# A change to a kernel

A Trainium2 kernel in raw Bass. Each change is traced through the code before it is run; then its result is given, and at the end why.

## The inputs

From the reference program:

~~~python
kernel_name = 'mk_seq_postln_d1_jaxref_r4_c2d5fe'
~~~

The reference program's inputs, by name, type and shape:

~~~text
L0_attn_x: float32 [16, 512, 256]
L0_attn_Wq: float32 [256, 256]
L0_attn_Wk: float32 [256, 256]
L0_attn_Wv: float32 [256, 256]
L0_attn_Wo: float32 [256, 256]
L0_ffn_k0: bool [512, 1024]
L0_ffn_k1: bool [1024, 1024]
L0_ffn_k2: bool [1024, 256]
L0_ffn_s0: float32 []
L0_ffn_s1: float32 []
L0_ffn_s2: float32 []
~~~

## The kernel

This version passes the check below. Parts that the changes do not touch are left out, as marked.

~~~python
from contextlib import ExitStack
import numpy as np
import concourse.bass as bass
from concourse import mybir
from concourse.alu_op_type import AluOpType as ALU
ACT = mybir.ActivationFunctionType
F32 = mybir.dt.float32
F16 = mybir.dt.float16
F32R = mybir.dt.float32r
U8 = mybir.dt.uint8
P = 128
B, T, D = 16, 512, 256
H = 16
DH = D // H
C = T // P
G = D // P
PAIRS = P // (2 * DH)
F = 1024
FT = F // P
PHI_EPS = 1e-6
LN_EPS = 1e-5
CLAMP = 18.0
X_SCALE = 2.0 ** 11
H1_SCALE = 2.0 ** 6
H2_SCALE = 2.0 ** -4
ATT_JOBS = 14
COMBOS = 4
STACK_IN = 16 * 3 * PAIRS * COMBOS
FFN_JOBS = 22
CONST_IN = 4 * 16
class Tally:
    def __init__(self, sem, per_sequence):
        self.sem, self.per = sem, per_sequence
    def at(self, b, n):
        return b * self.per + n
def layer_kernel(nc, x, x_t, wq_t, wk_t, wv_t, wo_t, k0, k1, k2, s_in, causal_in, blocks_in, ident_in, out):
    x_rows = x.rearrange("b (c p) d -> b p c d", p=P)
    out_rows = out.rearrange("b (c p) d -> b p c d", p=P)
    xt_rows = x_t.rearrange("b (g p) t -> b p g t", p=P)
    ctx = ExitStack()
    with ctx:
        def sb(name, shape, dt=F32):
            return ctx.enter_context(nc.sbuf_tensor(name, shape, dt))
        def sem(name):
            return ctx.enter_context(nc.semaphore(name))
        def tally(name, per):
            return Tally(sem(name), per)
        wq, wk, wv, wo = (sb(n, [P, G, D]) for n in ("wq", "wk", "wv", "wo"))
        causal = sb("causal", [P, P])
        blocks = sb("blocks", [P, P])
        ident = sb("ident", [P, P])
        ident16 = sb("ident16", [P, P], F16)
        w0 = sb("w0", [P, G, F], F16)
        w1 = sb("w1", [P, FT, F], F16)
        w2 = sb("w2", [P, FT, D], F16)
        s_raw = sb("s_raw", [P, 3])
        s_neg = sb("s_neg", [P, 3])
        s_sign = sb("s_sign", [P, 3])
        s_abs = sb("s_abs", [P, 3])
        c0 = sb("c0", [P, 1])
        c1 = sb("c1", [P, 2])
        out_scale = sb("out_scale", [P, 2])
        phi_eps = sb("phi_eps", [P, 1])
        consts = sb("consts", [P, 2])
        xt_sb = sb("xt_sb", [P, G, T])
        x_sb = sb("x_sb", [P, C, D])
        soft = sb("soft", [P, 2, T])
        qf = sb("qf", [P, G, T])
        kf = sb("kf", [P, G, T])
        k_parts = sb("k_parts", [P, 2, G, T], F32R)
        q_parts = sb("q_parts", [P, 2, G, T], F32R)
        k_stack = sb("k_stack", [P, G, PAIRS, T], F32R)
        q_stack = sb("q_stack", [P, G, PAIRS, 2, T], F32R)
        zc = sb("zc", [P, G, T])
        vpad = sb("vpad", [P, C, H // 2, 4 * DH])
        k_tok = sb("k_tok", [P, C - 1, D])
        s_sb = sb("s_sb", [P, 4, 4, P])
        kv_sb = sb("kv_sb", [P, G, P])
        den = sb("den", [P, G, T])
        attn = sb("attn", [P, G, P])
        r1 = sb("r1", [P, C, D])
        st1 = sb("st1", [P, 7])
        mv1 = sb("mv1", [P, C, 2])
        rs1 = sb("rs1", [P, C, 2])
        x1 = sb("x1", [P, C, D])
        x1h = sb("x1h", [P, C, D], F16)
        x1l = sb("x1l", [P, C, D], F16)
        x1_keep = sb("x1_keep", [P, C, D])
        x1t = sb("x1t", [P, 2, G, T], F16)
        h1 = sb("h1", [P, 2, FT, T], F16)
        h2 = sb("h2", [P, 2, FT, T], F16)
        raw = h2[:].bitcast(U8).rearrange("p h m t -> p (h m t)")
        k0_raw = raw[:, 0:2 * G * F].rearrange("p (g n) -> p g n", n=F)
        k1_raw = raw[:, 2 * G * F:(2 * G + FT) * F].rearrange("p (g n) -> p g n", n=F)
        k2_raw = raw[:, (2 * G + FT) * F:(2 * G + FT) * F + FT * D].rearrange("p (g n) -> p g n", n=D)
        y = sb("y", [P, C, D])
        st2 = sb("st2", [P, 7])
        mv2 = sb("mv2", [P, C, 2])
        rs2 = sb("rs2", [P, C, 2])
        def bank(name):
            return ctx.enter_context(nc.psum_tensor(name, [P, 512], F32))
        ffn_ps = [bank("ffn_ps0"), bank("ffn_ps1")]
        att_ps = [bank("att_ps0"), bank("att_ps1")]
# ... lines 104 to 109 left out
        wk_in, wq_in, wvo_in = sem("wk_in"), sem("wq_in"), sem("wvo_in")
        const_in, k0_in, k1_in, k2_in = sem("const_in"), sem("k0_in"), sem("k1_in"), sem("k2_in")
        scal = sem("scal")
        lnc_ready = sem("lnc_ready")
        zeroed = sem("zeroed")
        w0_ready, w12_ready = sem("w0_ready"), sem("w12_ready")
        xt_in = tally("xt_in", 16)
        x_in = [tally(f"x_in{c}", 16) for c in range(C)]
        y_out = [tally(f"y_out{c}", 16) for c in range(C)]
        att_full = tally("att_full", ATT_JOBS)
        clamped = tally("clamped", 4)
        exped = tally("exped", 4)
        logged = tally("logged", 4)
        feat = tally("feat", 4)
        scanned = tally("scanned", G)
        high_part = tally("high_part", 2 * G)
        low_part = tally("low_part", 2 * G)
        stack_in = [tally(f"stack_in{g}", STACK_IN) for g in range(G)]
        qz_ready = tally("qz_ready", G)
        v_ready = tally("v_ready", C)
        kt_ready = tally("kt_ready", C - 1)
        s_full = tally("s_full", 4 * C)
        s_done = tally("s_done", 4 * C)
        num_full = tally("num_full", C)
        kv_full = tally("kv_full", C - 1)
        kv_ready = tally("kv_ready", C - 1)
        den_ready = tally("den_ready", G)
        rden_ready = tally("rden_ready", C)
        attn_ready = tally("attn_ready", C)
        ln1_sum = tally("ln1_sum", C)
        ln1_step = tally("ln1_step", 2 * C)
        ln1_stat = tally("ln1_stat", 2 * C)
        x1_ready = tally("x1_ready", C)
        x1h_ready = tally("x1h_ready", C)
        x1l_ready = tally("x1l_ready", C)
        ffn_full = tally("ffn_full", FFN_JOBS)
        x1_kept = tally("x1_kept", 1)
        x1t_ready = [tally(f"x1t_ready{i}", 1) for i in range(2)]
        high_ready = tally("high_ready", 2 * FT)
        low_ready = tally("low_ready", 2 * FT)
        ln2_sum = tally("ln2_sum", C)
        ln2_step = tally("ln2_step", 2 * C)
        ln2_stat = tally("ln2_stat", 2 * C)
        y_ready = tally("y_ready", C)
        print("SBUF left", nc.sbuf_bytes_remaining)
        block = ctx.enter_context(nc.Block())
        @block.sync
        def _(sp):
            def load_x(b):
                sp.dma_start(xt_sb[:], xt_rows[b]).then_inc(xt_in.sem, 16)
            def stack(b):
                for of_q in range(2):
                    for g in range(G):
                        sp.wait_ge(high_part.sem, high_part.at(b, 2 * of_q + g + 1))
                        sp.wait_ge(low_part.sem, low_part.at(b, 2 * of_q + g + 1))
                        for i, a in ((i, a) for i in range(COMBOS) for a in range(PAIRS)):
                            to, of = 2 * DH * i, 2 * DH * a
                            if not of_q:
                                sp.dma_start(k_stack[to:to + 2 * DH, g, a, :].bitcast(F32),
                                             k_parts[of:of + 2 * DH, i % 2, g, :].bitcast(F32)).then_inc(stack_in[g].sem, 16)
                                continue
                            for par in range(2):
                                head = slice(of + DH * par, of + DH * (par + 1))
                                sp.dma_start(q_stack[to + DH * par:to + DH * (par + 1), g, a, par, :].bitcast(F32),
                                             q_parts[head, i // 2, g, :].bitcast(F32)).then_inc(stack_in[g].sem, 16)
            def load_rows(b, c):
                sp.dma_start(x_sb[:, c, :], x_rows[b, :, c, :]).then_inc(x_in[c].sem, 16)
            def reload(b):
                sp.wait_ge(att_full.sem, att_full.at(b - 1, 6))
                load_x(b)
                for c in range(C):
                    sp.wait_ge(ln1_sum.sem, ln1_sum.at(b - 1, c + 1))
                    load_rows(b, c)
            def store(f):
                for c in range(C):
                    sp.wait_ge(y_ready.sem, y_ready.at(f, c + 1))
                    sp.dma_start(out_rows[f, :, c, :], y[:, c, :]).then_inc(y_out[c].sem, 16)
            sp.dma_start(wk[:], wk_t.rearrange("(g p) n -> p g n", p=P)).then_inc(wk_in, 16)
            load_x(0)
            sp.dma_start(wq[:], wq_t.rearrange("(g p) n -> p g n", p=P)).then_inc(wq_in, 16)
            sp.dma_start(wv[:], wv_t.rearrange("(g p) n -> p g n", p=P)).then_inc(wvo_in, 16)
            sp.dma_start(wo[:], wo_t.rearrange("(g p) n -> p g n", p=P)).then_inc(wvo_in, 16)
            for c in range(C):
                load_rows(0, c)
            sp.dma_start(k0_raw, k0.rearrange("(g p) n -> p g n", p=P)).then_inc(k0_in, 16)
            sp.dma_start(k1_raw, k1.rearrange("(g p) n -> p g n", p=P)).then_inc(k1_in, 16)
            sp.dma_start(k2_raw, k2.rearrange("(g p) n -> p g n", p=P)).then_inc(k2_in, 16)
            sp.wait_ge(zeroed, 2)
            stack(0)
            reload(1)
            with sp.Fori(0, B - 2) as f:
                stack(f + 1)
                reload(f + 2)
                store(f)
            stack(B - 1)
            store(B - 2)
            store(B - 1)
            for c in range(C):
                sp.wait_ge(y_out[c].sem, y_out[c].at(B, 16))
        @block.tensor
        def _(pe):
            def att_bank(b, n, first=False):
                if n >= 12:
                    pe.wait_ge(ln1_sum.sem, ln1_sum.at(b, n - 11))
                elif n >= 10:
                    pe.wait_ge(den_ready.sem, den_ready.at(b, n - 9))
                elif n >= 8:
                    pe.wait_ge(kt_ready.sem, kt_ready.at(b, n - 6))
                elif n >= 6:
                    pe.wait_ge(v_ready.sem, v_ready.at(b, 2 * (n - 5)))
                elif n >= 2:
                    pe.wait_ge(feat.sem, feat.at(b, n - 1))
                elif not first:
                    pe.wait_ge(ln1_sum.sem, ln1_sum.at(b - 1, C - 1 + n))
                return att_ps[n % 2]
            def hidden1_bank(f, m):
                if m < 2:
                    pe.wait_ge(x1t_ready[m].sem, x1t_ready[m].at(f, 1))
                elif m < 4:
                    pe.wait_ge(s_done.sem, s_done.at(f, 4 * C + 2))
                else:
                    pe.wait_ge(low_ready.sem, low_ready.at(f, m - 3))
                return h1_ps[m % 4]
            def ffn_bank(f, n):
                if n >= 4 + 2 * FT:
                    pe.wait_ge(ln2_sum.sem, ln2_sum.at(f, C + n - 3 - 2 * FT))
                elif n >= 4 + FT:
                    pe.wait_ge(low_ready.sem, low_ready.at(f, n - 3))
                elif n >= 2 + FT:
                    pe.wait_ge(low_ready.sem, low_ready.at(f, n - 5))
                else:
                    pe.wait_ge(ln2_sum.sem, ln2_sum.at(f, C - 1 + n))
                return ffn_ps[n % 2]
            def project(b, n, w, g, first=False):
                ps = att_bank(b, n, first)
                for d in range(G):
                    mm = pe.matmul(ps[:], w[:, d, g * P:(g + 1) * P], xt_sb[:, d, :],
                                   start=(d == 0), stop=(d == G - 1))
                mm.then_inc(att_full.sem, 1)
            def project_v(b, half):
                ps = att_bank(b, 4 + half)
                for i in range(2):
                    c = 2 * half + i
                    for d in range(G):
                        mm = pe.matmul(ps[:, i * D:(i + 1) * D], xt_sb[:, d, c * P:(c + 1) * P], wv[:, d, :],
                                       start=(d == 0), stop=(d == G - 1))
                mm.then_inc(att_full.sem, 1)
            def transpose_k(b, n, chunks):
                ps = att_bank(b, n)
                pe.wait_ge(feat.sem, feat.at(b, 2))
                for i, c in enumerate(chunks):
                    for g in range(G):
                        mm = pe.transpose(ps[:, i * D + g * P:i * D + (g + 1) * P],
                                          kf[:, g, c * P:(c + 1) * P], ident[:])
                mm.then_inc(att_full.sem, 1)
            def scores(b, f, c, job):
                n = c * 4 + job
                if n >= 2:
                    pe.wait_ge(s_done.sem, s_done.at(b, n + 1))
                elif f is not None:
                    pe.wait_ge(low_ready.sem, low_ready.at(f, FT - 1 + n))
                g = job // 2
                if c == 0:
                    pe.wait_ge(stack_in[g].sem, stack_in[g].at(b, STACK_IN))
                for i in range(2):
                    a = 2 * (job % 2) + i
                    mm = pe.matmul(s_ps[job % 2][:, i * 2 * P:(i + 1) * 2 * P],
                                   k_stack[:, g, a, c * P:(c + 1) * P],
                                   q_stack[:, g, a, :, c * P:(c + 1) * P], start=True, stop=True)
                mm.then_inc(s_full.sem, 1)
            def denominator(b, n, g):
                ps = att_bank(b, n)
                pe.wait_ge(qz_ready.sem, qz_ready.at(b, g + 1))
                pe.matmul(ps[:], blocks[:], zc[:, g, :], start=True, stop=True).then_inc(att_full.sem, 1)
            def weigh(b, c):
                if c > 0:
                    pe.wait_ge(kv_ready.sem, kv_ready.at(b, c))
                    for g in range(G):
                        pe.matmul(num_v[:, g, :], kv_sb[:, g, :], qf[:, g, c * P:(c + 1) * P],
                                  start=(g == 0), stop=False, skip_group_check=True)
                pe.wait_ge(v_ready.sem, v_ready.at(b, c + 1))
                pe.wait_ge(s_done.sem, s_done.at(b, 4 * (c + 1) + 2))
# ... lines 292 to 309 left out
            def project_out(b, c):
                ps = att_bank(b, 10 + c)
                pe.wait_ge(attn_ready.sem, attn_ready.at(b, c + 1))
                for g in range(G):
                    mm = pe.matmul(ps[:, 0:D], attn[:, g, :], wo[:, g, :],
                                   start=(g == 0), stop=(g == G - 1))
                mm.then_inc(att_full.sem, 1)
            def transpose_x1(f, half):
                ps = ffn_bank(f, half)[:].bitcast(F16).rearrange("p (c h g t) -> p c h g t", c=2, h=2, g=G)
                pe.wait_ge(x1l_ready.sem, x1l_ready.at(f, 2 * half + 2))
                for i in range(2):
                    for h, part in enumerate((x1h, x1l)):
                        for g in range(G):
                            mm = pe.transpose(ps[:, i, h, g, :],
                                              part[:, 2 * half + i, g * P:(g + 1) * P], ident16[:])
                mm.then_inc(ffn_full.sem, 1)
            def hidden1(f, m):
                ps = hidden1_bank(f, m)
                if m == 0:
                    pe.wait_ge(x1t_ready[0].sem, x1t_ready[0].at(f, 1))
                    pe.wait_ge(x1t_ready[1].sem, x1t_ready[1].at(f, 1))
                for d in range(G):
                    for h in range(2):
                        mm = pe.matmul(ps[:], w0[:, d, m * P:(m + 1) * P], x1t[:, h, d, :],
                                       start=(d == 0 and h == 0), stop=(d == G - 1 and h == 1))
                mm.then_inc(ffn_full.sem, 1)
            def hidden2(f, m, start=0, stop=FT):
                ps = ffn_ps[m % 2]
                if start == 0:
                    ffn_bank(f, 2 + FT + m)
                for d in range(start, stop):
                    if m == 0:
                        pe.wait_ge(low_ready.sem, low_ready.at(f, d + 1))
                    for h in range(2):
                        mm = pe.matmul(ps[:], w1[:, d, m * P:(m + 1) * P], h1[:, h, d, :],
                                       start=(d == 0 and h == 0), stop=(d == FT - 1 and h == 1))
                if stop == FT:
                    mm.then_inc(ffn_full.sem, 1)
            def ffn_out(f, c):
                ps = ffn_bank(f, 2 + 2 * FT + c)
                for d in range(FT):
                    if c == 0:
                        pe.wait_ge(low_ready.sem, low_ready.at(f, FT + d + 1))
                    for h in range(2):
                        mm = pe.matmul(ps[:, 0:D], h2[:, h, d, c * P:(c + 1) * P], w2[:, d, :],
                                       start=(d == 0 and h == 0), stop=(d == FT - 1 and h == 1))
                mm.then_inc(ffn_full.sem, 1)
            def step(b, f):
# ... lines 358 to 402 left out
                for c in range(C):
# ... lines 404 to 415 left out
                    if ffn:
                        hidden2(f, 4 + c, 6, FT)
                    if ffn and c == C - 1:
                        ffn_out(f, 0)
                    if att:
                        project_out(b, c)
                if ffn:
                    ffn_out(f, 1)
                    ffn_out(f, 2)
                    ffn_out(f, 3)
            pe.wait_ge(wvo_in, 32)
            pe.wait_ge(wk_in, 16)
            pe.wait_ge(wq_in, 16)
            pe.wait_ge(const_in, CONST_IN)
            pe.wait_ge(zeroed, 2)
            step(0, None)
            pe.wait_ge(scal, 8)
            pe.wait_ge(w0_ready, 2 + G)
            pe.wait_ge(w12_ready, 2 * FT)
            with pe.Fori(0, B - 1) as f:
                step(f + 1, f)
            step(None, B - 1)
        @block.scalar
        def _(act):
            def exp_log(b, n):
                s = soft[:, n % 2, :]
                act.wait_ge(clamped.sem, clamped.at(b, n + 1))
                act.activation(s, s, ACT.Exp).then_inc(exped.sem, 1)
                act.wait_ge(exped.sem, exped.at(b, n + 1))
                act.activation(s, s, ACT.Ln, bias=1.0).then_inc(logged.sem, 1)
            def high_features(b, n):
                act.wait_ge(feat.sem, feat.at(b, n + 1))
                to, of = ((k_parts, kf), (q_parts, qf))[n // 2]
                act.activation(to[:, 0, n % 2, :], of[:, n % 2, :], ACT.Copy).then_inc(high_part.sem, 1)
            def pad_v(b, half):
                act.wait_ge(att_full.sem, att_full.at(b, 4 + half + 1))
                for i in range(2):
                    c = 2 * half + i
                    to = vpad[:, c, :, :].rearrange("p a (q e) -> p a q e", e=DH)[:, :, 0:4:3, :]
                    of = att_ps[half][:, i * D:(i + 1) * D].rearrange("p (a q e) -> p a q e", q=2, e=DH)
                    act.activation(to, of, ACT.Copy).then_inc(v_ready.sem, 1)
            def keep_k(b, n, chunks):
                act.wait_ge(att_full.sem, att_full.at(b, n + 1))
                for i, c in enumerate(chunks):
                    act.activation(k_tok[:, c, :], att_ps[n % 2][:, i * D:(i + 1) * D],
                                   ACT.Copy).then_inc(kt_ready.sem, 1)
            def denominator(b, g):
                act.wait_ge(att_full.sem, att_full.at(b, 9 + g))
                act.activation(den[:, g, :], att_ps[g][:], ACT.Identity, bias=phi_eps[:]).then_inc(den_ready.sem, 1)
            def high_x1(b, c):
                act.wait_ge(x1_ready.sem, x1_ready.at(b, c + 1))
                act.activation(x1h[:, c, :], x1[:, c, :], ACT.Copy, scale=X_SCALE).then_inc(x1h_ready.sem, 1)
            def keep_x1(f):
                act.wait_ge(x1_ready.sem, x1_ready.at(f, C))
                act.wait_ge(ln2_sum.sem, ln2_sum.at(f, C))
                act.activation(x1_keep[:], x1[:], ACT.Copy).then_inc(x1_kept.sem, 1)
            def keep_x1t(f):
                act.wait_ge(ffn_full.sem, ffn_full.at(f, 1))
                act.activation(x1t[:, :, :, 0:2 * P].rearrange("p h g (c t) -> p c (h g) t", c=2),
                               ffn_ps[0][:].bitcast(F16).rearrange("p (c h t) -> p c h t", c=2, h=2 * G),
                               ACT.Copy).then_inc(x1t_ready[0].sem, 1)
            def high(f, layer, m):
                n = layer * FT + m
                act.wait_ge(ffn_full.sem, ffn_full.at(f, 2 + n + 1))
                to, of = ((h1, h1_ps[m % 4]), (h2, ffn_ps[m % 2]))[layer]
                act.activation(to[:, 0, m, :], of[:], ACT.Relu).then_inc(high_ready.sem, 1)
            def step(b, f, prepare=lambda: None):
                att, ffn = b is not None, f is not None
                if att:
                    exp_log(b, 0)
                if ffn:
                    keep_x1t(f)
                if att:
                    exp_log(b, 1)
                    high_features(b, 0)
                if ffn:
                    high(f, 0, 0)
                if att:
                    exp_log(b, 2)
                    high_features(b, 1)
                if ffn:
                    high(f, 0, 1)
                    high(f, 0, 2)
                if att:
                    exp_log(b, 3)
                    high_features(b, 2)
                if ffn:
                    high(f, 0, 3)
                if att:
                    high_features(b, 3)
                    pad_v(b, 0)
                if ffn:
                    high(f, 0, 4)
                    high(f, 0, 5)
                if att:
                    pad_v(b, 1)
                if ffn:
                    high(f, 0, 6)
                    high(f, 0, 7)
                    keep_x1(f)
                    high(f, 1, 0)
                if att:
                    keep_k(b, 6, (0, 1))
                    keep_k(b, 7, (2,))
                if ffn:
                    high(f, 1, 1)
                if att:
                    denominator(b, 0)
                    denominator(b, 1)
                if ffn:
                    high(f, 1, 2)
                    high(f, 1, 3)
                prepare()
                for c in range(C):
                    if att and c > 0:
                        high_x1(b, c - 1)
                    if ffn:
                        high(f, 1, 4 + c)
                if att:
                    high_x1(b, C - 1)
            def signs():
                act.wait_ge(scal, 6)
                act.wait_ge(k1_in, 16)
                act.wait_ge(k2_in, 16)
                for d in range(FT):
                    act.activation(w1[:, d, :], k1_raw[:, d, :], ACT.Identity, bias=c1[:, 1:2],
                                   scale=c1[:, 0:1]).then_inc(w12_ready, 1)
                for d in range(FT):
                    act.activation(w2[:, d, :], k2_raw[:, d, :], ACT.Copy, bias=-1.0,
                                   scale=2.0).then_inc(w12_ready, 1)
            act.dma_start(causal[:], causal_in).then_inc(const_in, 16)
            act.dma_start(blocks[:], blocks_in).then_inc(const_in, 16)
            act.dma_start(ident[:], ident_in).then_inc(const_in, 16)
            act.dma_start(s_raw[:], s_in).then_inc(const_in, 16)
            act.sem_inc(x1_kept.sem, 1)
            act.sem_inc(ln2_sum.sem, C)
            for c in range(C):
                act.sem_inc(y_out[c].sem, 16)
            act.preload_act_table_set("natural_log_exp_and_others")
            act.wait_ge(scal, 1)
            step(0, None, signs)
            with act.Fori(0, B - 1) as f:
                step(f + 1, f)
            step(None, B - 1)
        @block.vector
        def _(dve):
            def clamp(b, n):
                dve.wait_ge(att_full.sem, att_full.at(b, n + 1))
                dve.tensor_scalar(soft[:, n % 2, :], att_ps[n % 2][:], CLAMP, None,
                                  ALU.min).then_inc(clamped.sem, 1)
            def features(b, n):
                dve.wait_ge(logged.sem, logged.at(b, n + 1))
                to = (kf, qf)[n // 2][:, n % 2, :]
                dve.scalar_tensor_tensor(out=to, in0=soft[:, n % 2, :], scalar=PHI_EPS,
                                         in1=att_ps[n % 2][:], op0=ALU.add, op1=ALU.max).then_inc(feat.sem, 1)
            def prefix(b, g):
                dve.wait_ge(feat.sem, feat.at(b, g + 1))
                dve.tensor_tensor_scan(out=zc[:, g, :], data0=kf[:, g, :], data1=kf[:, g, :], initial=0.0,
                                       op0=ALU.add, op1=ALU.bypass).then_inc(scanned.sem, 1)
            def mask_scores(b, c, job):
                n = c * 4 + job
                dve.wait_ge(s_full.sem, s_full.at(b, n + 1))
                dve.tensor_tensor(s_sb[:, job, :, :], s_ps[job % 2][:].rearrange("p (h t) -> p h t", t=P),
                                  causal[:].unsqueeze(1).to_broadcast([P, 4, P]),
                                  ALU.mult).then_inc(s_done.sem, 1)
            def invert(b, c):
                dve.wait_ge(den_ready.sem, den_ready.at(b, G))
                dve.reciprocal(den[:, :, c * P:(c + 1) * P],
                               den[:, :, c * P:(c + 1) * P]).then_inc(rden_ready.sem, 1)
            def divide(b, c):
                dve.wait_ge(rden_ready.sem, rden_ready.at(b, c + 1))
                dve.wait_ge(num_full.sem, num_full.at(b, c + 1))
                dve.tensor_tensor(attn[:], num_v, den[:, :, c * P:(c + 1) * P], ALU.mult).then_inc(attn_ready.sem, 1)
            def keep_state(b, c):
                dve.wait_ge(kv_full.sem, kv_full.at(b, c + 1))
                dve.tensor_tensor(kv_sb[:], kv_v, blocks[:].unsqueeze(1).to_broadcast([P, G, P]),
                                  ALU.mult).then_inc(kv_ready.sem, 1)
            def statistics(b, c, r, st, mv, step_):
                dve.bn_stats(st[:, 0:6], r[:, c, :]).then_inc(step_.sem, 1)
                dve.wait_ge(step_.sem, step_.at(b, 2 * c + 1))
                dve.tensor_copy(st[:, 6:7], st[:, 0:1])
                dve.bn_aggr(mv[:, c, :], st[:, 0:6]).then_inc(step_.sem, 1)
            def norm1(b, c):
                n = 10 + c
                dve.wait_ge(att_full.sem, att_full.at(b, n + 1))
                dve.wait_ge(x_in[c].sem, x_in[c].at(b, 16))
                dve.tensor_tensor(r1[:, c, :], att_ps[n % 2][:, 0:D], x_sb[:, c, :],
                                  ALU.add).then_inc(ln1_sum.sem, 1)
                dve.wait_ge(ln1_sum.sem, ln1_sum.at(b, c + 1))
                statistics(b, c, r1, st1, mv1, ln1_step)
            def normalise1(b, c):
                dve.wait_ge(ln1_stat.sem, ln1_stat.at(b, 2 * c + 2))
                dve.wait_ge(x1_kept.sem, x1_kept.at(b, 1))
                dve.tensor_scalar(x1[:, c, :], r1[:, c, :], mv1[:, c, 0:1], rs1[:, c, 1:2], ALU.subtract,
                                  ALU.mult).then_inc(x1_ready.sem, 1)
            def normalise2(f, c):
                dve.wait_ge(ln2_stat.sem, ln2_stat.at(f, 2 * c + 2))
                dve.tensor_scalar(y[:, c, :], y[:, c, :], mv2[:, c, 0:1], rs2[:, c, 1:2], ALU.subtract,
                                  ALU.mult).then_inc(y_ready.sem, 1)
            def low_x1(b, c):
                dve.wait_ge(x1h_ready.sem, x1h_ready.at(b, c + 1))
                dve.scalar_tensor_tensor(out=x1l[:, c, :], in0=x1[:, c, :], scalar=X_SCALE,
                                         in1=x1h[:, c, :], op0=ALU.mult,
                                         op1=ALU.subtract).then_inc(x1l_ready.sem, 1)
            def keep_x1t(f):
                dve.wait_ge(ffn_full.sem, ffn_full.at(f, 2))
                dve.tensor_copy(x1t[:, :, :, 2 * P:4 * P].rearrange("p h g (c t) -> p c (h g) t", c=2),
                                ffn_ps[1][:].bitcast(F16).rearrange("p (c h t) -> p c h t", c=2, h=2 * G)
                                ).then_inc(x1t_ready[1].sem, 1)
            def low(f, layer, m):
                n = layer * FT + m
                to, of = ((h1, h1_ps[m % 4]), (h2, ffn_ps[m % 2]))[layer]
                dve.wait_ge(high_ready.sem, high_ready.at(f, n + 1))
                dve.scalar_tensor_tensor(out=to[:, 1, m, :], in0=of[:], scalar=0.0,
                                         in1=to[:, 0, m, :], op0=ALU.max,
                                         op1=ALU.subtract).then_inc(low_ready.sem, 1)
            def norm2(f, c):
                n = c
                dve.wait_ge(ffn_full.sem, ffn_full.at(f, 2 + 2 * FT + c + 1))
                dve.wait_ge(x1_kept.sem, x1_kept.at(f, 2))
                dve.wait_ge(y_out[c].sem, y_out[c].at(f, 16))
                dve.scalar_tensor_tensor(out=y[:, c, :], in0=ffn_ps[n % 2][:, 0:D], scalar=out_scale[:, 1:2],
                                         in1=x1_keep[:, c, :], op0=ALU.mult,
                                         op1=ALU.add).then_inc(ln2_sum.sem, 1)
                dve.wait_ge(ln2_sum.sem, ln2_sum.at(f, C + c + 1))
                statistics(f, c, y, st2, mv2, ln2_step)
            def step(b, f, prepare=lambda: None):
# ... lines 643 to 656 left out
                if ffn:
                    low(f, 0, 1)
                if att:
                    features(b, 2)
                if ffn:
                    low(f, 0, 2)
                if att:
                    clamp(b, 3)
                    prefix(b, 1)
                if ffn:
                    low(f, 0, 3)
                if att:
                    features(b, 3)
                if ffn:
                    for m in range(4, FT):
                        low(f, 0, m)
                    low(f, 1, 0)
                    low(f, 1, 1)
                prepare()
                if att:
                    invert(b, 0)
                    invert(b, 1)
                if ffn:
                    low(f, 1, 2)
                if att:
                    invert(b, 2)
# ... lines 683 to 722 left out
            def first_weights():
                dve.wait_ge(k0_in, 16)
                for g in range(G):
                    dve.tensor_tensor(w0[:, g, :], k0_raw[:, g, :], k0_raw[:, G + g, :],
                                      ALU.subtract).then_inc(scal, 1)
                dve.wait_ge(scal, 10)
                for g in range(G):
                    dve.tensor_scalar(w0[:, g, :], w0[:, g, :], c0[:], None, ALU.mult).then_inc(w0_ready, 1)
            dve.sem_inc(s_done.sem, 2)
            dve.memset(phi_eps[:], PHI_EPS).then_inc(scal, 1)
            dve.memset(vpad[:], 0.0).then_inc(zeroed, 1)
            dve.wait_ge(const_in, CONST_IN)
            dve.tensor_scalar(s_neg[:], s_raw[:], 0.0, None, ALU.is_lt).then_inc(scal, 1)
            dve.wait_ge(scal, 2)
            dve.scalar_tensor_tensor(out=s_sign[:], in0=s_raw[:], scalar=0.0, in1=s_neg[:], op0=ALU.is_gt,
                                     op1=ALU.subtract).then_inc(scal, 1)
            dve.wait_ge(scal, 3)
            dve.tensor_tensor(s_abs[:], s_raw[:], s_sign[:], ALU.mult).then_inc(scal, 1)
            dve.tensor_scalar(c1[:, 0:1], s_sign[:, 1:2], 2 * H2_SCALE / H1_SCALE, None,
                              ALU.mult).then_inc(scal, 1)
            dve.tensor_scalar(c1[:, 1:2], s_sign[:, 1:2], -H2_SCALE / H1_SCALE, None,
                              ALU.mult).then_inc(scal, 1)
            dve.tensor_scalar(c0[:], s_sign[:, 0:1], 2 * H1_SCALE / X_SCALE, None, ALU.mult).then_inc(scal, 1)
            dve.tensor_copy(ident16[:], ident[:]).then_inc(scal, 1)
            dve.wait_ge(scal, 4)
            dve.tensor_scalar(out_scale[:, 0:1], s_abs[:, 0:1], s_abs[:, 1:2], 4.0 / H2_SCALE, ALU.mult,
                              ALU.mult).then_inc(w0_ready, 1)
            dve.wait_ge(w0_ready, 1)
            dve.tensor_scalar(out_scale[:, 1:2], out_scale[:, 0:1], s_raw[:, 2:3], None,
                              ALU.mult).then_inc(w0_ready, 1)
            step(0, None, first_weights)
            with dve.Fori(0, B - 1) as f:
                step(f + 1, f)
            step(None, B - 1)
        @block.gpsimd
        def _(pool):
            def low_features(b, n):
                pool.wait_ge(high_part.sem, high_part.at(b, n + 1))
                to, of = ((k_parts, kf), (q_parts, qf))[n // 2]
                g = n % 2
                pool.tensor_tensor(to[:, 1, g, :], of[:, g, :], to[:, 0, g, :].bitcast(F32),
                                   ALU.subtract).then_inc(low_part.sem, 1)
            def times_prefix(b, g):
                pool.wait_ge(scanned.sem, scanned.at(b, g + 1))
                pool.tensor_tensor(zc[:, g, :], qf[:, g, :], zc[:, g, :], ALU.mult).then_inc(qz_ready.sem, 1)
            def inverse_std(b, c, mv, rs, step_, stat):
                pool.wait_ge(step_.sem, step_.at(b, 2 * c + 2))
                pool.tensor_tensor(rs[:, c, 0:1], mv[:, c, 1:2], consts[:, 0:1], ALU.add).then_inc(stat.sem, 1)
                pool.wait_ge(stat.sem, stat.at(b, 2 * c + 1))
                pool.tensor_tensor(rs[:, c, 1:2], rs[:, c, 0:1], consts[:, 1:2], ALU.pow).then_inc(stat.sem, 1)
            def step(b, f):
                att, ffn = b is not None, f is not None
                if att:
                    for n in range(2 * G):
                        low_features(b, n)
                    times_prefix(b, 0)
                    times_prefix(b, 1)
                    for c in range(C - 1):
                        inverse_std(b, c, mv1, rs1, ln1_step, ln1_stat)
                if ffn:
                    inverse_std(f, 0, mv2, rs2, ln2_step, ln2_stat)
                if att:
                    inverse_std(b, C - 1, mv1, rs1, ln1_step, ln1_stat)
                if ffn:
                    for c in range(1, C):
                        inverse_std(f, c, mv2, rs2, ln2_step, ln2_stat)
            pool.memset(q_stack[:].bitcast(F32), 0.0).then_inc(zeroed, 1)
            pool.memset(consts[:, 0:1], LN_EPS)
            pool.memset(consts[:, 1:2], -0.5).then_inc(lnc_ready, 1)
            pool.wait_ge(lnc_ready, 1)
            pool.wait_ge(const_in, CONST_IN)
            step(0, None)
            with pool.Fori(0, B - 1) as f:
                step(f + 1, f)
            step(None, B - 1)
def kernel(L0_attn_x, L0_attn_Wq, L0_attn_Wk, L0_attn_Wv, L0_attn_Wo, L0_ffn_k0, L0_ffn_k1, L0_ffn_k2,
           L0_ffn_s0, L0_ffn_s1, L0_ffn_s2):
    import concourse.bacc as bacc
    from concourse.bass_utils import run_bass_kernel_spmd
    x = np.ascontiguousarray(L0_attn_x)
    p = np.arange(P)
    arrays = {
        "x": x,
        "x_t": np.ascontiguousarray(np.transpose(x, (0, 2, 1))),
        "wq_t": np.ascontiguousarray(np.transpose(L0_attn_Wq)),
        "wk_t": np.ascontiguousarray(np.transpose(L0_attn_Wk)),
        "wv_t": np.ascontiguousarray(np.transpose(L0_attn_Wv)),
        "wo_t": np.ascontiguousarray(np.transpose(L0_attn_Wo)),
        "k0": np.ascontiguousarray(L0_ffn_k0),
        "k1": np.ascontiguousarray(L0_ffn_k1),
        "k2": np.ascontiguousarray(L0_ffn_k2),
        "s": np.ascontiguousarray(np.broadcast_to(
            np.stack([np.asarray(L0_ffn_s0), np.asarray(L0_ffn_s1), np.asarray(L0_ffn_s2)])[None, :], (P, 3))),
        "causal": (p[:, None] <= p[None, :]).astype(np.float32),
        "blocks": (p[:, None] // DH == p[None, :] // DH).astype(np.float32),
        "ident": np.eye(P, dtype=np.float32),
    }
    nc = bacc.Bacc("TRN2", target_bir_lowering=False, num_devices=1)
    ins = [nc.dram_tensor(f"{n}_dram", a.shape, mybir.dt.from_np(a.dtype), kind="ExternalInput").ap()
           for n, a in arrays.items()]
    out = nc.dram_tensor("out_dram", (B, T, D), F32, kind="ExternalOutput").ap()
    layer_kernel(nc, *ins, out)
    r = run_bass_kernel_spmd(nc, [{f"{n}_dram": a for n, a in arrays.items()}], core_ids=[0])
    return r.results[0]["out_dram"]
~~~

## The check

Each version is built for the chip and then run in the instruction-level simulator with its race detector on. The run must end, and the outputs must be finite and agree with the reference within bounds. A version can fail by a data race, a semaphore race, a deadlock, NaN or inf, wrong values, a read of memory that it has not written, or a refusal by the build. The simulator fills memory that was never written with NaN and refuses most reads of bytes that still belong to an earlier tile.

## Change 1, to the kernel above

~~~diff
--- before.py
+++ after.py
@@ -25,15 +25,15 @@
 H2_SCALE = 2.0 ** -4
 ATT_JOBS = 14
 COMBOS = 4
-STACK_IN = 16 * 3 * PAIRS * COMBOS
+STACK_IN = 16 * PAIRS * COMBOS
 FFN_JOBS = 22
-CONST_IN = 4 * 16
+CONST_IN = 5 * 16
 class Tally:
     def __init__(self, sem, per_sequence):
         self.sem, self.per = sem, per_sequence
     def at(self, b, n):
         return b * self.per + n
-def layer_kernel(nc, x, x_t, wq_t, wk_t, wv_t, wo_t, k0, k1, k2, s_in, causal_in, blocks_in, ident_in, out):
+def layer_kernel(nc, x, x_t, wq_t, wk_t, wv_t, wo_t, k0, k1, k2, s_in, causal_in, blocks_in, ident_in, parity_in, out):
     x_rows = x.rearrange("b (c p) d -> b p c d", p=P)
     out_rows = out.rearrange("b (c p) d -> b p c d", p=P)
     xt_rows = x_t.rearrange("b (g p) t -> b p g t", p=P)
@@ -49,6 +49,7 @@
         causal = sb("causal", [P, P])
         blocks = sb("blocks", [P, P])
         ident = sb("ident", [P, P])
+        parity = sb("parity", [P, 2])
         ident16 = sb("ident16", [P, P], F16)
         w0 = sb("w0", [P, G, F], F16)
         w1 = sb("w1", [P, FT, F], F16)
@@ -68,9 +69,9 @@
         qf = sb("qf", [P, G, T])
         kf = sb("kf", [P, G, T])
         k_parts = sb("k_parts", [P, 2, G, T], F32R)
-        q_parts = sb("q_parts", [P, 2, G, T], F32R)
-        k_stack = sb("k_stack", [P, G, PAIRS, T], F32R)
-        q_stack = sb("q_stack", [P, G, PAIRS, 2, T], F32R)
+        q_parts = sb("q_parts", [P, 2, G, 2, T], F32R)
+        k_stack = sb("k_stack", [P, PAIRS, G, T], F32R)
+        q_stack = sb("q_stack", [P, PAIRS, G, 2, T], F32R)
         zc = sb("zc", [P, G, T])
         vpad = sb("vpad", [P, C, H // 2, 4 * DH])
         k_tok = sb("k_tok", [P, C - 1, D])
@@ -78,7 +79,6 @@
         kv_sb = sb("kv_sb", [P, G, P])
         den = sb("den", [P, G, T])
         attn = sb("attn", [P, G, P])
-        r1 = sb("r1", [P, C, D])
         st1 = sb("st1", [P, 7])
         mv1 = sb("mv1", [P, C, 2])
         rs1 = sb("rs1", [P, C, 2])
@@ -122,9 +122,12 @@
         logged = tally("logged", 4)
         feat = tally("feat", 4)
         scanned = tally("scanned", G)
-        high_part = tally("high_part", 2 * G)
-        low_part = tally("low_part", 2 * G)
-        stack_in = [tally(f"stack_in{g}", STACK_IN) for g in range(G)]
+        k_high = tally("k_high", G)
+        k_low = tally("k_low", G)
+        q_high = tally("q_high", 2 * G)
+        q_low = tally("q_low", 2 * G)
+        k_stacked = tally("k_stacked", STACK_IN)
+        q_stacked = tally("q_stacked", STACK_IN)
         qz_ready = tally("qz_ready", G)
         v_ready = tally("v_ready", C)
         kt_ready = tally("kt_ready", C - 1)
@@ -151,27 +154,30 @@
         ln2_step = tally("ln2_step", 2 * C)
         ln2_stat = tally("ln2_stat", 2 * C)
         y_ready = tally("y_ready", C)
-        print("SBUF left", nc.sbuf_bytes_remaining)
         block = ctx.enter_context(nc.Block())
         @block.sync
         def _(sp):
             def load_x(b):
                 sp.dma_start(xt_sb[:], xt_rows[b]).then_inc(xt_in.sem, 16)
             def stack(b):
-                for of_q in range(2):
-                    for g in range(G):
-                        sp.wait_ge(high_part.sem, high_part.at(b, 2 * of_q + g + 1))
-                        sp.wait_ge(low_part.sem, low_part.at(b, 2 * of_q + g + 1))
-                        for i, a in ((i, a) for i in range(COMBOS) for a in range(PAIRS)):
-                            to, of = 2 * DH * i, 2 * DH * a
-                            if not of_q:
-                                sp.dma_start(k_stack[to:to + 2 * DH, g, a, :].bitcast(F32),
-                                             k_parts[of:of + 2 * DH, i % 2, g, :].bitcast(F32)).then_inc(stack_in[g].sem, 16)
-                                continue
-                            for par in range(2):
-                                head = slice(of + DH * par, of + DH * (par + 1))
-                                sp.dma_start(q_stack[to + DH * par:to + DH * (par + 1), g, a, par, :].bitcast(F32),
-                                             q_parts[head, i // 2, g, :].bitcast(F32)).then_inc(stack_in[g].sem, 16)
+                for i in (0, 2, 1, 3):
+                    if i % 2 == 0:
+                        sp.wait_ge(k_high.sem, k_high.at(b, G))
+                    else:
+                        sp.wait_ge(k_low.sem, k_low.at(b, G))
+                    for a in range(PAIRS):
+                        sp.dma_start(k_stack[2 * DH * i:2 * DH * (i + 1), a].bitcast(F32),
+                                     k_parts[2 * DH * a:2 * DH * (a + 1), i % 2].bitcast(F32)
+                                     ).then_inc(k_stacked.sem, 16)
+                for i in range(COMBOS):
+                    if i // 2 == 0:
+                        sp.wait_ge(q_high.sem, q_high.at(b, 2 * G))
+                    else:
+                        sp.wait_ge(q_low.sem, q_low.at(b, 2 * G))
+                    for a in range(PAIRS):
+                        sp.dma_start(q_stack[2 * DH * i:2 * DH * (i + 1), a].bitcast(F32),
+                                     q_parts[2 * DH * a:2 * DH * (a + 1), i // 2].bitcast(F32)
+                                     ).then_inc(q_stacked.sem, 16)
             def load_rows(b, c):
                 sp.dma_start(x_sb[:, c, :], x_rows[b, :, c, :]).then_inc(x_in[c].sem, 16)
             def reload(b):
@@ -194,7 +200,6 @@
             sp.dma_start(k0_raw, k0.rearrange("(g p) n -> p g n", p=P)).then_inc(k0_in, 16)
             sp.dma_start(k1_raw, k1.rearrange("(g p) n -> p g n", p=P)).then_inc(k1_in, 16)
             sp.dma_start(k2_raw, k2.rearrange("(g p) n -> p g n", p=P)).then_inc(k2_in, 16)
-            sp.wait_ge(zeroed, 2)
             stack(0)
             reload(1)
             with sp.Fori(0, B - 2) as f:
@@ -270,12 +275,13 @@
                     pe.wait_ge(low_ready.sem, low_ready.at(f, FT - 1 + n))
                 g = job // 2
                 if c == 0:
-                    pe.wait_ge(stack_in[g].sem, stack_in[g].at(b, STACK_IN))
+                    pe.wait_ge(k_stacked.sem, k_stacked.at(b, STACK_IN))
+                    pe.wait_ge(q_stacked.sem, q_stacked.at(b, STACK_IN))
                 for i in range(2):
                     a = 2 * (job % 2) + i
                     mm = pe.matmul(s_ps[job % 2][:, i * 2 * P:(i + 1) * 2 * P],
-                                   k_stack[:, g, a, c * P:(c + 1) * P],
-                                   q_stack[:, g, a, :, c * P:(c + 1) * P], start=True, stop=True)
+                                   k_stack[:, a, g, c * P:(c + 1) * P],
+                                   q_stack[:, a, g, :, c * P:(c + 1) * P], start=True, stop=True)
                 mm.then_inc(s_full.sem, 1)
             def denominator(b, n, g):
                 ps = att_bank(b, n)
@@ -427,7 +433,7 @@
             pe.wait_ge(wk_in, 16)
             pe.wait_ge(wq_in, 16)
             pe.wait_ge(const_in, CONST_IN)
-            pe.wait_ge(zeroed, 2)
+            pe.wait_ge(zeroed, 1)
             step(0, None)
             pe.wait_ge(scal, 8)
             pe.wait_ge(w0_ready, 2 + G)
@@ -445,8 +451,13 @@
                 act.activation(s, s, ACT.Ln, bias=1.0).then_inc(logged.sem, 1)
             def high_features(b, n):
                 act.wait_ge(feat.sem, feat.at(b, n + 1))
-                to, of = ((k_parts, kf), (q_parts, qf))[n // 2]
-                act.activation(to[:, 0, n % 2, :], of[:, n % 2, :], ACT.Copy).then_inc(high_part.sem, 1)
+                g = n % 2
+                if n < G:
+                    act.activation(k_parts[:, 0, g, :], kf[:, g, :], ACT.Copy).then_inc(k_high.sem, 1)
+                    return
+                for par in range(2):
+                    act.activation(q_parts[:, 0, g, par, :], qf[:, g, :], ACT.Identity,
+                                   scale=parity[:, par:par + 1]).then_inc(q_high.sem, 1)
             def pad_v(b, half):
                 act.wait_ge(att_full.sem, att_full.at(b, 4 + half + 1))
                 for i in range(2):
@@ -546,6 +557,7 @@
             act.dma_start(causal[:], causal_in).then_inc(const_in, 16)
             act.dma_start(blocks[:], blocks_in).then_inc(const_in, 16)
             act.dma_start(ident[:], ident_in).then_inc(const_in, 16)
+            act.dma_start(parity[:], parity_in).then_inc(const_in, 16)
             act.dma_start(s_raw[:], s_in).then_inc(const_in, 16)
             act.sem_inc(x1_kept.sem, 1)
             act.sem_inc(ln2_sum.sem, C)
@@ -568,6 +580,13 @@
                 to = (kf, qf)[n // 2][:, n % 2, :]
                 dve.scalar_tensor_tensor(out=to, in0=soft[:, n % 2, :], scalar=PHI_EPS,
                                          in1=att_ps[n % 2][:], op0=ALU.add, op1=ALU.max).then_inc(feat.sem, 1)
+            def low_q(b, g):
+                for par in range(2):
+                    dve.wait_ge(q_high.sem, q_high.at(b, 2 * g + par + 1))
+                    dve.scalar_tensor_tensor(out=q_parts[:, 1, g, par, :], in0=qf[:, g, :],
+                                             scalar=parity[:, par:par + 1],
+                                             in1=q_parts[:, 0, g, par, :].bitcast(F32), op0=ALU.mult,
+                                             op1=ALU.subtract).then_inc(q_low.sem, 1)
             def prefix(b, g):
                 dve.wait_ge(feat.sem, feat.at(b, g + 1))
                 dve.tensor_tensor_scan(out=zc[:, g, :], data0=kf[:, g, :], data1=kf[:, g, :], initial=0.0,
@@ -599,14 +618,14 @@
                 n = 10 + c
                 dve.wait_ge(att_full.sem, att_full.at(b, n + 1))
                 dve.wait_ge(x_in[c].sem, x_in[c].at(b, 16))
-                dve.tensor_tensor(r1[:, c, :], att_ps[n % 2][:, 0:D], x_sb[:, c, :],
+                dve.wait_ge(x1_kept.sem, x1_kept.at(b, 1))
+                dve.tensor_tensor(x1[:, c, :], att_ps[n % 2][:, 0:D], x_sb[:, c, :],
                                   ALU.add).then_inc(ln1_sum.sem, 1)
                 dve.wait_ge(ln1_sum.sem, ln1_sum.at(b, c + 1))
-                statistics(b, c, r1, st1, mv1, ln1_step)
+                statistics(b, c, x1, st1, mv1, ln1_step)
             def normalise1(b, c):
                 dve.wait_ge(ln1_stat.sem, ln1_stat.at(b, 2 * c + 2))
-                dve.wait_ge(x1_kept.sem, x1_kept.at(b, 1))
-                dve.tensor_scalar(x1[:, c, :], r1[:, c, :], mv1[:, c, 0:1], rs1[:, c, 1:2], ALU.subtract,
+                dve.tensor_scalar(x1[:, c, :], x1[:, c, :], mv1[:, c, 0:1], rs1[:, c, 1:2], ALU.subtract,
                                   ALU.mult).then_inc(x1_ready.sem, 1)
             def normalise2(f, c):
                 dve.wait_ge(ln2_stat.sem, ln2_stat.at(f, 2 * c + 2))
@@ -667,8 +686,13 @@
                     low(f, 0, 3)
                 if att:
                     features(b, 3)
-                if ffn:
-                    for m in range(4, FT):
+                    low_q(b, 0)
+                if ffn:
+                    low(f, 0, 4)
+                if att:
+                    low_q(b, 1)
+                if ffn:
+                    for m in range(5, FT):
                         low(f, 0, m)
                     low(f, 1, 0)
                     low(f, 1, 1)
@@ -756,12 +780,10 @@
             step(None, B - 1)
         @block.gpsimd
         def _(pool):
-            def low_features(b, n):
-                pool.wait_ge(high_part.sem, high_part.at(b, n + 1))
-                to, of = ((k_parts, kf), (q_parts, qf))[n // 2]
-                g = n % 2
-                pool.tensor_tensor(to[:, 1, g, :], of[:, g, :], to[:, 0, g, :].bitcast(F32),
-                                   ALU.subtract).then_inc(low_part.sem, 1)
+            def low_k(b, g):
+                pool.wait_ge(k_high.sem, k_high.at(b, g + 1))
+                pool.tensor_tensor(k_parts[:, 1, g, :], kf[:, g, :], k_parts[:, 0, g, :].bitcast(F32),
+                                   ALU.subtract).then_inc(k_low.sem, 1)
             def times_prefix(b, g):
                 pool.wait_ge(scanned.sem, scanned.at(b, g + 1))
                 pool.tensor_tensor(zc[:, g, :], qf[:, g, :], zc[:, g, :], ALU.mult).then_inc(qz_ready.sem, 1)
@@ -773,8 +795,8 @@
             def step(b, f):
                 att, ffn = b is not None, f is not None
                 if att:
-                    for n in range(2 * G):
-                        low_features(b, n)
+                    for g in range(G):
+                        low_k(b, g)
                     times_prefix(b, 0)
                     times_prefix(b, 1)
                     for c in range(C - 1):
@@ -786,7 +808,6 @@
                 if ffn:
                     for c in range(1, C):
                         inverse_std(f, c, mv2, rs2, ln2_step, ln2_stat)
-            pool.memset(q_stack[:].bitcast(F32), 0.0).then_inc(zeroed, 1)
             pool.memset(consts[:, 0:1], LN_EPS)
             pool.memset(consts[:, 1:2], -0.5).then_inc(lnc_ready, 1)
             pool.wait_ge(lnc_ready, 1)
@@ -816,6 +837,7 @@
         "causal": (p[:, None] <= p[None, :]).astype(np.float32),
         "blocks": (p[:, None] // DH == p[None, :] // DH).astype(np.float32),
         "ident": np.eye(P, dtype=np.float32),
+        "parity": (p[:, None] // DH % 2 == np.arange(2)[None, :]).astype(np.float32),
     }
     nc = bacc.Bacc("TRN2", target_bir_lowering=False, num_devices=1)
     ins = [nc.dram_tensor(f"{n}_dram", a.shape, mybir.dt.from_np(a.dtype), kind="ExternalInput").ap()
~~~

### Trace

1. Hunks in order.
 - Constants: `STACK_IN` 768 to 256, `CONST_IN` 64 to 80, new `parity_in`, new `parity` [P,2].
 - `q_parts` gains a parity axis; `k_stack` and `q_stack` swap `g` and `a`; `r1` goes.
 - `high_part`, `low_part`, `stack_in[g]` become `k_high`, `k_low`, `q_high`, `q_low`, `k_stacked`, `q_stacked`.
 - SP `stack` is rewritten and loses its `zeroed` wait; the print goes.
 - PE `scores` takes new waits and indices; `zeroed` becomes 1.
 - ACT `high_features` splits into k and q with `scale=parity[...]`; a fifth constant DMA.
 - DVE gains `low_q`; `norm1` and `normalise1` work in `x1`.
 - Pool: `low_features` becomes `low_k` (k only); the `q_stack` memset goes; the host adds the `parity` array.

2. Counts. PAIRS = 128/32 = 4 and COMBOS = 4. K stack: 4 values of `i` times 4 of `a` is 16 DMAs, 16·16 = 256. Q stack: also 16 DMAs, 256. Both equal `STACK_IN`. Constants: causal, blocks, ident, parity, s_raw make five, 80. `zeroed` has one increment left (the `vpad` memset), matching `pe.wait_ge(zeroed, 1)`. The totals agree.

3. Space, per partition in bytes. Weights wq..wo 8192; four masks 1792; w0, w1, w2 24576; xt_sb, x_sb, soft, qf, kf 20480; parts and stacks in the old form 65536; zc to r1 33792; x1 to x1t 16384; h1 and h2 32768; y 4096. That is 207616, and about 480 for the small tiles if each is rounded to 32. The change adds 8192 for `q_parts`, 32 for `parity`, and drops 4096 for `r1`: about 212224. The Trainium skill's SBUF page gives 224 KiB less 16 KiB of descriptor scratch, about 212992. Several hundred bytes remain: tight, but it fits on this sum.

4. Are all of `q_stack`'s bytes written without the memset? `q_stack[2 * DH * i:2 * DH * (i + 1), a]` covers 32 partitions for each `i` in 0..3 and every `a`, with all of G, 2, T. Yes. For p in pair a, `parity[p, par]` is 1 only where p//16 % 2 equals par, so the other head's rows arrive as zeros. K combos by `i % 2` are high, low, high, low; Q by `i // 2` are high, high, low, low; all four products occur. The matmul slices `[:, a, g, ...]` keep their shapes.

5. Who orders the first read of `parity`? DVE waits `const_in` at 80 before `step(0, ...)`. ACT waits only `scal` 1, but `high_features(0, 2)` first waits `feat` 3, which DVE increments after its `const_in` wait. Ordered. ACT's per-partition scale and DVE's `scalar=` are [P,1] SBUF fp32 operands, legal on both engines.

6. `low_q` on DVE: could it stall? `low_q(b, 0)` waits `q_high` 4b+2 from ACT `high_features(b, 2)`, which needs only feat 3; ACT reaches it after `exp_log(b, 3)`, whose clamp precedes. `low_q(b, 1)` needs `high_features(b, 3)`, feat 4, and `features(b, 3)` precedes. `low(f, 0, 4)` between them needs `high(f, 0, 4)`, behind `pad_v(b, 0)`, which does not wait on `low_q`. PE `scores` 0 already waits `low_ready` for seven lows, later than `low_q(b, 1)` on DVE. No cycle is found in printed lines.

7. Reuse of parts and stacks at b+1. `k_parts` is rewritten after feat(b+1), which rests on `att_full` of a projection that PE issues after the scores of b, each of whose c = 0 jobs waited for `k_stacked` and `q_stacked` in full. The Trainium skill's tensor page has matmuls start and complete in program order, so old reads have ended. The same chain protects `q_parts` and both stacks, and no partial semaphore count is used.

8. `x1` in place of `r1`. `norm1(b, c)` waits `x1_kept` b+1: one initial increment plus b copies, so `keep_x1(b-1)` has read the old rows. `keep_x1` waits on `ln2_sum` 4f+4, which the initial 4 plus earlier steps supply. `normalise1` overwrites in place after `ln1_stat`, itself after both statistics operations. Ordered.

9. Removed waits on Pool. Old `step` ran `low_features` for n = 0..3, with `pool.wait_ge(high_part.sem, high_part.at(b, n + 1))`. For n = 2 and 3 that wait followed ACT's `act.wait_ge(feat.sem, feat.at(b, n + 1))`, so Pool knew that `features(b, 2)` and `features(b, 3)` had written `qf`. New `step` runs `low_k(b, 0)` and `low_k(b, 1)`, whose waits reach `k_high` 2b+2, hence only feat 4b+2. What then tells `times_prefix` that `qf` is ready?

10. `times_prefix(b, g)` has one wait, `pool.wait_ge(scanned.sem, scanned.at(b, g + 1))`, then reads `qf[:, g, :]`. `scanned` is incremented by `prefix(b, g)`, which waits `feat.at(b, g + 1)`: counts 1 and 2, the two halves of `kf`. It says nothing of `qf` except through DVE's own order. In that order the printed lines are `features(b, 2)`, `low(f, 0, 2)`, `clamp(b, 3)`, `prefix(b, 1)`, `low(f, 0, 3)`, `features(b, 3)`. So `scanned` 2b+2 is reached before DVE issues `features(b, 3)`, the writer of `qf[:, 1, :]`.

11. Trip b = 0, g = 1. Pool has seen `k_high` 2 and `scanned` 2. The write of `qf[:, 1, :]` waits `logged` 4, the last Exp and Ln pair on ACT. Neither `k_high` nor `scanned` follows it, and no other Pool wait lies between. The read and the write are unordered. Middle trip b = 7: the read needs `scanned` 16 while the write is the 32nd feat; `low(f, 0, 3)` also sits between, and the same gap stands. Last trip b = 15 repeats it.

12. Could timing hide it? Pool's `low_k(0, 1)` and `times_prefix(0, 0)` take time, and the skill's GPSIMD page puts two-input Pool work near half of VectorE's speed, so the write may land first and values may be right. That is timing, not order; a detector working from semaphores still sees an unordered pair. If Pool came first, it would read unwritten `qf` at b = 0, or the previous sequence's rows later. `prefix(b, 0)` is in left-out lines; the g = 1 case does not need it.

13. Weighing. Counts, layout, parity and the `x1` merge close; space is tight but fits on the sum. The fault is certain on every schedule: the Pool read of `qf[:, 1, :]` has lost its order against the DVE write. An unwritten read or NaN is possible only if Pool runs ahead. The forecast is a data race on `qf`.

Verdict before the run: it fails with a data race (chance of passing: 5 in 100).

### Result

The version failed with a data race.

~~~text
RaceCondition: Single-core race (core 0)
READ(qf) without proper synchronization with prior op WRITE(qf) which is DVE instruction #18, but this READ is only synchronized with DVE instructions through #17.
Prior Instruction I-1703 : DVE TensorScalarPtr wait:S[logged]>=3 out=[dt.float32@qf_set:[[1024, 128], [1, 512]]] in=[dt.float32@soft_set:[[1024, 128], [1, 512]], 0.000001, dt.float32@att_ps0_set:[[512, 128], [1, 512]]] op0=AluOpType.add reverse0=False op1=AluOpType.max reverse1=False apply_transpose=False is_tensor_scalar_addr=False is_scalar_tensor_tensor=True is_tensor_tensor_scan=False negate_second_output=False  update:S[feat]++1
Current Instruction I-2316 :  PL TensorTensor wait:S[scanned]>=1 out=[dt.float32@zc_set:[[1024, 128], [1, 512]]] in=[dt.float32@qf_set:[[1024, 128], [1, 512]], dt.float32@zc_set:[[1024, 128], [1, 512]]] op=AluOpType.mult  update:S[qz_ready]++1
~~~

## Trying a fix

Steps 9 to 11 found this fault. The message shows its g = 0 half: `times_prefix(0, 0)`, with scanned>=1, is ordered only through DVE #17, while `features(0, 2)`, with logged>=3, is #18. Each half of `qf` needs its own `feat` count: 4b+3 and 4b+4.

~~~diff
--- before.py
+++ after.py
@@ -787,4 +787,5 @@
             def times_prefix(b, g):
                 pool.wait_ge(scanned.sem, scanned.at(b, g + 1))
+                pool.wait_ge(feat.sem, feat.at(b, G + g + 1))
                 pool.tensor_tensor(zc[:, g, :], qf[:, g, :], zc[:, g, :], ALU.mult).then_inc(qz_ready.sem, 1)
             def inverse_std(b, c, mv, rs, step_, stat):
~~~

`feat` 4b+3 and 4b+4 are raised by the DVE writes of the two halves of `qf`, so both Pool reads follow their writers; the `scanned` wait still covers `zc`. Neither `features` call needs `qz_ready`, and the old Pool waits came no earlier, so a new deadlock is unlikely. No bytes are added. The remaining risk is a second fault behind this race, in `low_q`, the in-place `x1` or the left-out lines. Chance of passing: 86 in 100.

The patched version passed the check.

The run confirms that the version with both `feat` waits passes, with no deadlock and no further race; the patched version was not run on a chip. The patch cures the fault: Pool waits for the write of the `qf` half that it reads. It gives up no overlap that the data allowed and no part of the change.

## Why change 1 failed

The deciding rule is from the overview page of the Trainium skill: engines run in parallel and are ordered only by semaphores. A chip could therefore read stale or unwritten `qf`. In the passing kernel, the calls of `low_features` for n = 2 and 3 stood before `times_prefix` on Pool, and their waits for `high_part` 3 and 4 covered both halves; the change moved that work to DVE.

The trace in hindsight. The forecast was right, and steps 9 to 11 decided it. The trace argued from g = 1, whereas the message reports g = 0, the same missing wait one half earlier; step 12 had noted only that the g = 1 case does not need the left-out lines. Recounted, 16 DMAs and 256 per stack, `const_in` 80, 212224 bytes against about 212,800, and `scanned` 16 against feat 32 at b = 7 all hold. The pass of the patched version settles the doubts on space, stalls in `low_q`, stack reuse and the `x1` merge for the build and the simulator only.

To carry over. When work moves from one engine to another, list the waits that left with it and check that each later read or write on the old engine is still ordered, by its own wait or through earlier ones, after the accesses it conflicts with, not merely after an earlier instruction of their engine.
